# A change to a kernel

A Trainium2 kernel in raw Bass. Each change is traced through the code before it is run; then its result is given, and at the end why.

## The inputs

From the reference program:

~~~python
kernel_name = 'mk_adaln_ffn_d1_seqx_r4_e3c43f'
~~~

The reference program's inputs, by name, type and shape:

~~~text
x: float32 [16, 256, 512]
cond_2048: float32 [16, 512]
L0_cond_W_emb: float32 [512, 1024]
L0_cond_b_emb: float32 [1024]
L0_cond_g_norm: float32 [512]
L0_cond_W_qkv: float32 [512, 1536]
L0_cond_g_q: float32 [32]
L0_cond_g_k: float32 [32]
L0_cond_W_out: float32 [512, 512]
L0_ffn_w_fc: float32 [2048, 512]
L0_ffn_w_proj: float32 [512, 2048]
~~~

## The kernel

This version passes the check below. Parts that the changes do not touch are left out, as marked.

~~~python
from contextlib import ExitStack
import concourse.bass as bass
from concourse import mybir
F32 = mybir.dt.float32
F16 = mybir.dt.float16
BF16 = mybir.dt.bfloat16
ACT = mybir.ActivationFunctionType
ALU = mybir.AluOpType
AX = mybir.AxisListType.X
P = 128
B, N, D = 16, 256, 512
HEADS = 16
DH = D // HEADS
F = 4 * D
TT = N // P
KT = D // P
FT = F // P
HPG = P // DH
GROUPS = HEADS // HPG
QKV_W = 3 * D
# ... lines 21 to 23 left out
VW = DH + 1
# ... lines 25 to 27 left out
LO_Q, HI_Q, HI_K, LO_K = range(4)
V_SCALE = 16.0
WO_SCALE = 16.0
XN_SCALE = 16.0
XQ_SCALE = 16.0
WQ_SCALE = 64.0
# ... lines 34 to 67 left out
HSQ_AT = {2: (3,), 4: (4,), 5: (5,), 8: (6,), 9: (7,)}
SUMS_BEFORE = {0: [("h", n) for n in range(1, UNITS)] + [("q", 1)], 7: [("q", n) for n in range(2, 6)],
               10: [("q", n) for n in range(6, 8)]}
# ... lines 71 to 87 stand in the diff
def nth(b, per, k):
    return b * per + k
def tile_no(t):
    return TT - t
def live(b):
    return b is not None and not (isinstance(b, int) and b < 0)
def stages(i):
    if not isinstance(i, int):
        return i - 2, i - 1, i, i + 1, i + 2
    return tuple(b if 0 <= b < B else None for b in range(i - 2, i + 3))
def first(b):
    return isinstance(b, int) and b == 0
def filler(i, h):
    if isinstance(i, int) and i == 0 and h < len(SECOND_FILLER):
        return SECOND_FILLER[h]
    if isinstance(i, int) and i < 0:
        return FIRST_FILLER.get(h, [])
    if isinstance(i, int) and i == B - 1:
# ... lines 106 to 113 left out
def held(b):
    return isinstance(b, int) and b == 1
# ... lines 116 to 125 left out
def turn_uses(i):
    _, ffn, att, qkv, pre = stages(i)
# ... lines 128 to 139 left out
def adaln_ffn_kernel(nc, x, xT, condT, w_emb, b_emb, g_norm, g_qk, w_qkv, w_out, w_fcT, w_projT, out):
    with ExitStack() as ctx:
# ... lines 142 to 145 left out
        def sem(name):
            return ctx.enter_context(nc.semaphore(name))
        wq_hi = sb("wq_hi", [P, KT, QKV_W], F16)
        wq_lo = sb("wq_lo", [P, KT, QKV_W], F16)
        wo_hi = sb("wo_hi", [P, KT, D], F16)
        wo_lo = sb("wo_lo", [P, KT, D], F16)
        fc_t = sb("fc_t", [P, KT, F], F16)
        proj_t = sb("proj_t", [P, FT, D], F16)
        ident = sb("ident", [P, P])
# ... lines 155 to 157 left out
        cond_sb = sb("cond_sb", [P, KT, B])
        bemb_sb = sb("bemb_sb", [P, 2 * KT])
        gn_sb = sb("gn_sb", [P, KT])
        gqk_sb = sb("gqk_sb", [P, 2])
        g_k = sb("g_k", [P, 1])
        mod_a = sb("mod_a", [P, KT, B])
        mod_s = sb("mod_s", [P, KT, B])
        cur_a = sb("cur_a", [P, KT])
        cur_s = sb("cur_s", [P, KT])
# ... lines 167 to 169 left out
        inv = sb("inv", [P, 2])
# ... lines 171 to 183 left out
        rx_row = nc.dram_tensor("rx_row", (P, TT), F32).ap()
        rx_all = sb("rx_all", [P, N])
# ... lines 186 to 224 left out
        emb_raw = stk[:, :, :, :].rearrange("p h a n -> p (h a n)").bitcast(F32)
# ... lines 226 to 230 left out
        wq_raw = [fc_raw[:, 0:F], fc_raw[:, F:2 * F], hs_raw[:, 0:F]]
        wo_raw = fc_raw[:, 0:F]
        ffn_raw = [[proj_raw[:, 0:F], proj_raw[:, F:2 * F], hs_raw[:, F:2 * F], hg_raw[:, 0:F]],
                   [hq_raw[:, 0:F], hq_raw[:, F:2 * F], hs_raw[:, 0:F], hg_raw[:, F:2 * F]]]
        QB = [bank("QA"), bank("QB")]
        T = bank("T")
        FB = [bank("F0"), bank("F1")]
        YT = [T, FB[1]]
        SB = [bank("SA"), bank("SB")]
        PV = bank("PV")
        MB = [[FB[1], PV, QB[0], QB[1]]] * 2 + [[SB[0], PV, QB[0], QB[1]]] * 2
# ... lines 242 to 247 stand in the diff
        ld_fc = [sem(f"ld_fc{k}") for k in range(4)]
        ld_proj = [sem(f"ld_proj{k}") for k in range(4)]
# ... lines 250 to 252 left out
        ld_row = sem("ld_row")
        ld_all = sem("ld_all")
# ... lines 255 to 265 left out
        s_mod = sem("s_mod")
        s_gk = sem("s_gk")
# ... lines 268 to 273 stand in the diff
        s_tot = sem("s_tot")
        s_gam = sem("s_gam")
        s_thr = sem("s_thr")
        s_round = sem("s_round")
# ... lines 278 to 312 left out
        cur_s_r = sem("cur_s_r")
        msx_r = sem("msx_r")
        u_r = sem("u_r")
        xlo_r = sem("xlo_r")
# ... lines 317 to 329 left out
        rx_r = sem("rx_r")
# ... lines 331 to 356 left out
        def piece_bank(b, n):
            return SB[n - 2] if first(b) and n >= 2 else QB[n % 2]
        def maxima_bank(b, g, j):
            return (MB_FIRST if first(b) else MB)[g][j]
# ... lines 361 to 371 left out
        C_POOL = 7
        block = ctx.enter_context(nc.Block())
# ... lines 374 to 383 stand in the diff
                    sp.dma_start(ffn_raw[0][k], w_fcT[k * P:(k + 1) * P, :]).then_inc(ld_fc[k], 16)
# ... lines 385 to 391 stand in the diff
            def input_tokens(b):
# ... lines 393 to 398 stand in the diff
            def iteration(i):
                late, ffn, att, qkv, pre = stages(i)
                if pre is not None and not (isinstance(i, int) and i == 0):
                    input_tokens(pre)
                if isinstance(i, int) and i == -1:
                    fc_weights((0, 1))
                if first(att):
                    maxima_row(i, att)
                if pre is not None:
                    if live(pre - 1):
                        sp.wait_ge(xlo_r, nth(pre - 1, KT, KT))
                    sp.dma_start(xT_sb[:, :, :], xT[pre]).then_inc(ld_xT, 16)
                if isinstance(i, int) and i == -1:
                    fc_weights((2, 3))
                    sp.wait_ge(wq_l, 1)
                    sp.dma_start(wo_raw.rearrange("p (k n) -> p k n", k=KT),
                                 w_out.rearrange("(k p) n -> p k n", p=P)).then_inc(ld_wo, 16)
                    proj_weights(PROJ_ABS_ORDER)
                    input_tokens(pre + 1)
                if att is not None and not first(att):
                    maxima_row(i, att)
                if last(ffn):
                    sp.wait_ge(ssx_r, nth(ffn, TT, TT))
                    sp.dma_start(xtok[:, :, :], x_t[ffn]).then_inc(ld_last, 16)
                if late is not None:
                    if last(late):
                        for t in (1, 0):
                            sp.wait_ge(out_r, nth(late, TT, tile_no(t)))
                            sp.dma_start(out_t[late][:, t:t + 1, :], residue(late)[:, t:t + 1, :]).then_inc(st_out, 16)
                    else:
                        sp.wait_ge(out_r, nth(late, TT, TT))
                        sp.dma_start(out_t[late], xres[:, :, :]).then_inc(st_out, 16)
                if ffn is not None and not last(ffn):
                    if live(ffn - 1):
                        sp.wait_ge(st_out, nth(ffn - 1, 16, 16))
                    sp.dma_start(xres[:, :, :], x_t[ffn]).then_inc(ld_xres, 16)
# ... lines 435 to 442 stand in the diff
                        sp.wait_ge(s_done, nth(att, HEADS, HEADS))
                    else:
                        sp.wait_ge(emb_done, 1)
                    for j in range(HPG):
                        src, dst = slice(DH * j, DH * j + DH), slice(GROUPS * j, GROUPS * j + GROUPS)
                        for w in range(2):
                            sp.dma_start(stk[0:DH, dst, w, :], qkT[src, :, HI_Q + w, :]).then_inc(dma_stk[j], 16)
# ... lines 450 to 459 stand in the diff
            iteration(2)
            with sp.Fori(3, B - 2) as i:
# ... lines 462 to 464 left out
            sp.wait_ge(st_out, nth(B - 1, 16, 32))
        @block.gpsimd
        def _(pool):
            pool.memset(ones16[:, :], 1.0).then_inc(c_ones16, 1)
            pool.memset(ident[:, :], 0.0).then_inc(c_id, 1)
            pool.wait_ge(c_id, 1)
            pool.affine_select(out=ident[:, :], in_=ident[:, :], compare_op=ALU.not_equal, fill=1.0, base=0,
# ... lines 472 to 474 left out
            pool.memset(magic[:, :], MAGIC).then_inc(c_pool, 1)
            pool.memset(unmagic[:, :], -MAGIC).then_inc(c_pool, 1)
# ... lines 477 to 479 left out
            def first_weights():
                pool.wait_ge(emb_done, 1)
# ... lines 482 to 490 stand in the diff
                    for t in range(TT):
                        pool.wait_ge(var1_r, nth(ffn, TT, t + 1))
                        pool.tensor_tensor(rs1[:, t:t + 1], var1[:, t:t + 1], half[:, 0:1], ALU.pow
                                           ).then_inc(rs1_r, 1)
                def add_h(n):
# ... lines 496 to 498 left out
                    pool.tensor_tensor(acc[:, 0, :], hg[:, 0, :] if n == 1 else acc[:, 0, :], hg[:, n, :], ALU.add
                                       ).then_inc(sumh_r, 1)
                def add_q(n):
# ... lines 502 to 504 left out
                    pool.tensor_tensor(acc[:, 1, :], hq[:, 0, :] if n == 1 else acc[:, 1, :], hq[:, n, :], ALU.add
# ... lines 506 to 514 left out
                for h in range(HEADS):
# ... lines 516 to 521 left out
                    if h == rms_at(i) and pre is not None:
                        pool.wait_ge(msx_r, nth(pre, 1, 1))
# ... lines 524 to 534 left out
        def _(pe):
# ... lines 536 to 541 left out
            pe.wait_ge(ld_cond, 16)
            w_emb_sb = emb_raw.rearrange("p (k n) -> p k n", k=KT)
            for k in range(KT):
                pe.wait_ge(ld_emb[k], 16)
# ... lines 546 to 556 left out
            def weight_sums(w):
                pe.wait_ge(s_abs, 4 * (w + 1))
# ... lines 559 to 565 left out
            def split_mm(dst, x_hi, x_lo, w_hi, w_lo, first, last):
                pe.matmul(dst, x_hi, w_hi, start=first, stop=False)
                pe.matmul(dst, x_hi, w_lo, start=False, stop=False)
                return pe.matmul(dst, x_lo, w_hi, start=False, stop=last)
            def qkv_mm(dst, t, n, k):
                return split_mm(dst, xn_hi[:, k, t * P:(t + 1) * P], xn_lo[:, k, t * P:(t + 1) * P],
                                wq_hi[:, k, n * D:(n + 1) * D], wq_lo[:, k, n * D:(n + 1) * D],
                                k == 0, k == KT - 1)
            def first_pieces(n):
                t, w = PIECES[n]
                rows, cols = slice(t * P, (t + 1) * P), slice(w * D, (w + 1) * D)
                dst = piece_bank(0, n)[:, :]
                def low_input():
                    for k in range(KT):
                        pe.wait_ge(xlo_r, k + 1)
                        mm = pe.matmul(dst, xn_lo[:, k, rows], wq_hi[:, k, cols], start=False,
# ... lines 582 to 589 stand in the diff
                if n == 0:
                    keep_busy(SB[0], 4)
# ... lines 592 to 595 left out
                for k in range(KT):
                    pe.wait_ge(xhi_r, k + 1)
                    pe.matmul(dst, xn_hi[:, k, rows], wq_hi[:, k, cols], start=(k == 0), stop=False)
# ... lines 599 to 604 left out
            def iteration(i):
                late, ffn, att, qkv, pre = stages(i)
                def open_turn(use):
                    before = turn(i, use)
                    if not (isinstance(before, int) and before == 0):
# ... lines 610 to 616 stand in the diff
                    if k == KT - 1:
                        mm.then_inc(vproj_done, 1)
# ... lines 619 to 641 left out
                def group_max(g):
# ... lines 643 to 660 left out
                    for t in range(TT):
                        for j in range(HPG):
                            rows = slice(DH * j, DH * j + DH)
# ... lines 664 to 666 left out
                def scores(h):
                    if h < GROUPS:
                        pe.wait_ge(dma_stk[h], nth(att, 16 * ROW_COPIES, 16 * ROW_COPIES))
                    if h == 0:
                        pe.wait_ge(dma_m, nth(att, 16, 16))
                        if isinstance(att, int) and att == 0:
                            pe.wait_ge(s_ones, 1)
# ... lines 674 to 682 left out
                def values(h):
# ... lines 684 to 689 left out
                    for t in range(TT):
                        dst = PV[:, (t * HPG + j) * VW:(t * HPG + j + 1) * VW]
                        for k in range(TT):
                            ph = p_hi[:, h % (BEHIND + 1), k, t * P:(t + 1) * P]
                            pe.matmul(dst, ph, v_hi[:, k, h, :], start=(k == 0), stop=False)
                            pe.matmul(dst[:, 0:DH], ph, v_lo[:, k, h, :], start=False, stop=False)
                            mm = pe.matmul(dst, p_lo[:, h % (BEHIND + 1), k, t * P:(t + 1) * P], v_hi[:, k, h, :],
                                           start=False, stop=(k == TT - 1))
                    mm.then_inc(pv_done, 1)
                def heads_turn(g):
                    pe.wait_ge(o_r, nth(att, GROUPS, g + 1))
                    open_turn(("heads", g))
                    for t in range(TT):
                        mm = pe.transpose(T[:, t * P:(t + 1) * P], o_sb[:, g % 2, t, :], ident[:, :])
                    mm.then_inc(turned, 1)
                def between(item):
                    kind, n, c = item
                    if kind == "qkv" and qkv is not None:
                        t, w = PIECES[n]
                        if n == 0 and c == 0 and not first(qkv):
                            pe.wait_ge(xlo_r, nth(qkv, KT, KT))
                        if c == 0:
# ... lines 712 to 718 stand in the diff
                                pe.wait_ge(max_r, nth(att, HEADS, HEADS))
                        if first(qkv) and n < 2:
# ... lines 721 to 730 left out
                if ffn is not None:
                    pe.wait_ge(unturned, turn_base(i) - 1)
                    if isinstance(ffn, int) and ffn == 0:
                        pe.wait_ge(wo_h, 2)
# ... lines 735 to 765 left out
                for n in range(UNITS):
                    if ffn is not None:
# ... lines 768 to 778 left out
                        for m in range(2):
                            dst = FB[(n + 1) % 2][:, m * N:(m + 1) * N]
# ... lines 781 to 799 left out
                for h in range(HEADS):
# ... lines 801 to 830 left out
                    if kind == "rms" and pre is not None and early(pre):
                        pe.wait_ge(rx_r, nth(pre, 1, 1))
# ... lines 833 to 859 left out
        def _(act):
            def qkv_weights(ws):
                for w in ws:
                    act.wait_ge(ld_wq[w], 16)
                    act.activation(wq_hi[:, :, w * D:(w + 1) * D], wq_raw[w].rearrange("p (k n) -> p k n", k=KT),
                                   ACT.Identity, scale=WQ_SCALE).then_inc(wq_h, 1)
            def magnitudes(w, k):
                done = 4 * w + (PROJ_ABS_ORDER.index(k) if w else k)
                act.wait_ge((ld_fc, ld_proj)[w][k], 16)
                if done:
                    act.wait_ge(s_abs, done)
                act.activation(acc[:, :, :].rearrange("p s n -> p (s n)").bitcast(BF16), ffn_raw[w][k], ACT.Abs,
                               accum_out=parts[:, w, k:k + 1]).then_inc(s_abs, 1)
            def rounded(w, k):
                act.wait_ge(s_thr, 2 * (w + 1))
                act.wait_ge(s_abs, 4 * w + 4)
                act.activation(ffn_raw[w][k], ffn_raw[w][k], ACT.Identity, bias=magic[:, 0:1],
                               scale=inv[:, w:w + 1]).then_inc(s_round, 1)
            def signs(w, k):
# ... lines 879 to 885 stand in the diff
            def input_hi(b):
                act.wait_ge(cur_s_r, nth(b, 1, 1))
                if live(b - 1):
                    act.wait_ge(vproj_done, nth(b - 1, TT, TT))
                wait_scaled(act, b)
                for k in range(KT):
                    act.activation(xn_hi[:, k, :], u[:, k, :], ACT.Identity, bias=cur_s[:, k:k + 1]
                                   ).then_inc(xhi_r, 1)
            def input_squares(b):
                act.wait_ge(ld_xtok, nth(b, 16, 16))
                if live(b - 1):
                    act.wait_ge(msx_r, nth(b - 1, 1, 1))
                for t in range(TT):
                    if t or live(b - 1):
# ... lines 900 to 902 left out
            def iteration(i):
                late, ffn, att, qkv, pre = stages(i)
# ... lines 905 to 947 left out
                for h in range(HEADS):
                    if att is not None:
                        act.wait_ge(s_done, nth(att, HEADS, h + 1))
                        src = score_bank(att, h)[:, :]
                        act.activation(src, src, ACT.Exp, scale=LOGIT_SCALE).then_inc(p32_r, 1)
# ... lines 953 to 964 left out
                    if qkv is not None and h in square_at(qkv):
                        n = square_at(qkv)[h]
                        act.wait_ge(qk_done, nth(qkv, 4, n + 1))
                        if n >= 2 or live(qkv - 1):
# ... lines 969 to 972 left out
                    if held(pre) and h == 0:
                        input_squares(pre)
                    if isinstance(i, int) and i == -1 and h in FC_ABS_AT:
                        magnitudes(0, FC_ABS_AT[h])
                    if first(qkv) and h == FIRST_V_AT:
                        value_hi(qkv, 0)
                        value_hi(qkv, 1)
                    kind, n = turn_at(i).get(h, (None, 0))
# ... lines 981 to 986 stand in the diff
                        act.activation(qkT[:, :, (HI_Q, HI_K)[w], t * P:(t + 1) * P], T[:, :].rearrange("p (k n) -> p k n", k=KT),
                                       ACT.Identity, scale=g_k[:, 0:1] if w else 1.0).then_inc(qkhi_r, 1)
                    if kind == "heads" and att is not None:
                        heads_hi(i, att, n)
                    if isinstance(i, int) and i == 0 and h in SIGN_AT:
                        signs(*SIGN_AT[h])
                    if isinstance(i, int) and i == 0 and h in ACT_ROUND_AT:
                        rounded(0, ACT_ROUND_AT[h])
                if qkv is not None and not first(qkv):
# ... lines 996 to 998 left out
                if qkv is not None and not first(qkv):
                    value_hi(qkv, 1)
            def square_hidden(b, n):
                if live(b - 1) and n == 0:
                    act.wait_ge(sumq_r, nth(b - 1, UNITS - 1, UNITS - 1))
                act.activation(hq[:, n, :], hg[:, n, :], ACT.Square).then_inc(hsq_r, 1)
            def value_hi(b, t):
                act.wait_ge(vproj_done, nth(b, TT, t + 1))
                if live(b - 1):
# ... lines 1008 to 1010 left out
            def heads_hi(i, att, g):
                act.wait_ge(turned, turn(i, ("heads", g)) + 1)
                if live(att - 1) and g == 0:
# ... lines 1014 to 1026 stand in the diff
                dve.tensor_scalar(msx[:, :], ssx[:, :], 1.0 / D, EPS, ALU.mult, ALU.add).then_inc(msx_r, 1)
            dve.wait_ge(emb_done, 1)
            for n in range(2):
# ... lines 1030 to 1033 left out
            for k in range(KT):
                dve.tensor_scalar(mod_a[:, k, :], PV[:, k * B:(k + 1) * B], bemb_sb[:, k:k + 1],
                                  gn_sb[:, k:k + 1], ALU.add, ALU.mult).then_inc(s_mod, 1)
# ... lines 1037 to 1047 stand in the diff
                dve.tensor_scalar(ffn_raw[w][k], ffn_raw[w][k], inv[:, w:w + 1], MAGIC, ALU.mult, ALU.add
                                  ).then_inc(s_dround, 1)
            def fc_cut(k):
# ... lines 1051 to 1057 stand in the diff
            def magnitude(w):
                dve.wait_ge(s_tot, w + 1)
                dve.tensor_reduce(gam[:, w:w + 1], FB[w][:, 0:4], AX, ALU.add).then_inc(s_gam, 1)
                dve.wait_ge(s_gam, 2 * w + 1)
                dve.tensor_scalar(gam[:, w:w + 1], gam[:, w:w + 1], 1.0 / (D * F), None, ALU.mult
                                  ).then_inc(s_gam, 1)
                dve.wait_ge(s_gam, 2 * w + 2)
                dve.tensor_scalar(den[:, w:w + 1], gam[:, w:w + 1], EPS, None, ALU.add).then_inc(s_thr, 1)
# ... lines 1066 to 1082 stand in the diff
                dve.reciprocal(g_inv[:, :], gam[:, 0:1]).then_inc(s_gam, 1)
                dve.scalar_tensor_tensor(g_both[:, :], gam[:, 0:1], -1.0, gam[:, 1:2], ALU.mult, ALU.mult
                                         ).then_inc(s_gam, 1)
            def last_weights():
                dve.wait_ge(s_gam, 7)
            def input_lo(b, k):
                if k == 0:
                    dve.wait_ge(cur_s_r, nth(b, 1, 1))
                dve.wait_ge(xhi_r, nth(b, KT, k + 1))
                dve.scalar_tensor_tensor(xn_lo[:, k, :], u[:, k, :], cur_s[:, k:k + 1], xn_hi[:, k, :],
                                         ALU.add, ALU.subtract).then_inc(xlo_r, 1)
            def value_lo(b, t):
                dve.wait_ge(vhi_r, nth(b, TT, t + 1))
                dve.scalar_tensor_tensor(v_lo[:, t, :, :], QB[t][:, :].rearrange("p (h d) -> p h d", h=HEADS),
                                         V_SCALE / QKV_SCALE, v_hi[:, t, :, 0:DH], ALU.mult, ALU.subtract).then_inc(vlo_r, 1)
# ... lines 1098 to 1105 left out
            def norm_stats(b, t):
# ... lines 1107 to 1112 left out
                dve.tensor_scalar(var1[:, t:t + 1], mv[:, t, 1:2], 1.0 / XN_SCALE ** 2,
                                  EPS * (Y_SCALE / XN_SCALE) ** 2, ALU.mult, ALU.add).then_inc(var1_r, 1)
            def norm_bias(b, t):
                dve.wait_ge(rs1_r, nth(b, TT, t + 1))
                dve.scalar_tensor_tensor(nb1[:, t:t + 1], mv[:, t, 0:1], -1.0, rs1[:, t:t + 1],
                                         ALU.mult, ALU.mult).then_inc(nb1_r, 1)
            def y_lo(i, b, t):
                half_y = slice(t * P, (t + 1) * P)
                dve.wait_ge(yhi_r, nth(b, TT, t + 1))
                dve.tensor_tensor(yT_lo[:, :, half_y], YT[t][:, :].rearrange("p (k n) -> p k n", k=KT),
                                  yT_hi[:, :, half_y], ALU.subtract).then_inc(unturned, 1)
# ... lines 1124 to 1133 left out
            def heads_lo(att, g):
                dve.wait_ge(ohi_r, nth(att, GROUPS, g + 1))
                dve.tensor_tensor(oT_lo[:, g, :], T[:, 0:N], oT_hi[:, g, :], ALU.subtract).then_inc(unturned, 1)
            def result(b, t):
# ... lines 1138 to 1140 left out
                if t == 0 or live(b - 1):
                    dve.wait_ge(out_r, nth(b, TT, 1) if t == 0 else nth(b - 1, TT, TT))
                dve.scalar_tensor_tensor(res[:, :], colsum[:, :], c1[:, t:t + 1], FB[t][:, :],
                                         ALU.mult, ALU.subtract).then_inc(res_r, 1)
            def residual(b, t):
# ... lines 1146 to 1150 left out
                dve.scalar_tensor_tensor(residue(b)[:, t, :], res[:, :], c2[:, t:t + 1], residue(b)[:, t, :],
                                         ALU.mult, ALU.add).then_inc(out_r, 1)
            def add_squares(b, n):
                dve.wait_ge(hsq_r, nth(b, UNITS, n + 1))
                if n > 1:
                    dve.wait_ge(sumq_r, nth(b, UNITS - 1, n - 1))
                else:
# ... lines 1158 to 1163 stand in the diff
                dve.tensor_scalar(cur_a[:, :], mod_a[:, :, bass.ds(b, 1)].rearrange("p k o -> p (k o)"),
                                  XQ_SCALE, None, ALU.mult).then_inc(cur_a_r, 1)
            def scale_input(b, k):
                rx_by_t = rx_all[:, :].rearrange("q (p t) -> q t p", t=TT)
                if k == 0:
                    dve.wait_ge(ld_all, nth(b, 16, 0))
                    dve.wait_ge(cur_a_r, nth(b, 1, 1))
                    dve.wait_ge(ld_xT, nth(b, 16, 16))
                by_t = xT_sb[:, k, :].rearrange("q (t p) -> q t p", t=TT)
# ... lines 1173 to 1183 stand in the diff
                    if att is not None:
                        for k in ks:
# ... lines 1186 to 1204 left out
                    result(late, 0)
                if late is not None and last(ffn):
# ... lines 1207 to 1213 stand in the diff
                            input_lo(qkv, k)
                    if n == MAX_TURN_UNIT and att is not None:
                        dve.wait_ge(turned, turn(i, ("max", 0)) + 1)
                        if live(att - 1):
                            dve.wait_ge(dma_m, nth(att - 1, 16, 16))
# ... lines 1219 to 1230 stand in the diff
                                                 ALU.mult, ALU.subtract).then_inc(hlo_r, 1)
                    if last(ffn):
                        for k in TAIL_SUMS.get(n, ()):
                            add_squares(ffn, k)
                    if n == MSX_UNIT and pre is not None and not first(pre) and not held(pre) and not held(qkv):
                        mean_square(pre)
                if late is not None and not last(ffn):
                    residual(late, 0)
                for h in range(HEADS):
                    if att is not None and h % HPG == BEHIND - 1 and h > HPG:
                        heads_out(att, h // HPG - 1)
                    if att is not None:
                        dve.wait_ge(phi_r, nth(att, HEADS, h + 1))
                        if h > BEHIND or live(att - 1):
                            dve.wait_ge(pv_done, nth(att, HEADS, h - BEHIND) if h > BEHIND else
                                        nth(att - 1, HEADS, HEADS))
                        dve.tensor_tensor(p_lo[:, h % (BEHIND + 1), :, :],
                                          score_bank(att, h)[:, :].rearrange("p (k n) -> p k n", k=TT),
# ... lines 1249 to 1260 stand in the diff
                    if qkv is not None and h in square_at(qkv):
                        n = square_at(qkv)[h]
                        dve.wait_ge(qsq_r, nth(qkv, 4, n + 1))
                        if n >= 2 or live(qkv - 1):
                            dve.wait_ge(rqk_r, nth(qkv, 4, n - 1) if n >= 2 else nth(qkv - 1, 4, 3 + n))
                        dve.tensor_reduce(ssq[:, n % 2, :], sq[:, n % 2, :, :], AX, ALU.add).then_inc(ssq_r, 1)
                    if qkv is not None and h in norm_at(qkv):
                        n = norm_at(qkv)[h]
                        dve.wait_ge(rqk_r, nth(qkv, 4, n + 1))
                        dve.tensor_tensor(qkn[:, n % 2, :].rearrange("p (h d) -> p h d", h=HEADS),
                                          piece_bank(qkv, n)[:, :].rearrange("p (h d) -> p h d", h=HEADS),
                                          rqk[:, n % 2, :].unsqueeze(2).to_broadcast([P, HEADS, DH]), ALU.mult
                                          ).then_inc(qkn_r, 1)
                    if first(qkv) and h == FIRST_V_AT:
# ... lines 1275 to 1277 left out
                    if kind == "piece" and qkv is not None:
                        t, w = PIECES[n]
                        dve.wait_ge(qkhi_r, nth(qkv, 4, n + 1))
                        src = T[:, :].rearrange("p (k n) -> p k n", k=KT)
                        hi, lo = (qkT[:, :, s, t * P:(t + 1) * P] for s in ((HI_Q, LO_Q), (HI_K, LO_K))[w])
                        if w:
                            dve.scalar_tensor_tensor(lo, src, g_k[:, 0:1], hi, ALU.mult, ALU.subtract
                                                     ).then_inc(unturned, 1)
# ... lines 1286 to 1291 stand in the diff
                        for k in range(KT):
                            dve.scalar_tensor_tensor(u[:, k, :], xT_sb[:, k, :], cur_a[:, k:k + 1], T[:, 0:N],
                                                     ALU.mult, ALU.mult).then_inc(u_r if k < KT - 1 else unturned, 1)
                    if kind == "stats" and ffn is not None:
                        dve.wait_ge(turned, turn(i, ("stats", 0)) + 1)
                        if live(ffn - 1):
                            dve.wait_ge(c_r, nth(ffn - 1, 2, 2))
                        dve.tensor_scalar(st[:, :, :].rearrange("p s t -> p (s t)"), T[:, 0:2 * TT], 1.0 / F, None,
                                          ALU.mult).then_inc(unturned, 1)
                        dve.wait_ge(unturned, turn(i, ("stats", 0)) + 1)
                        dve.tensor_tensor(st2[:, :], st[:, 0, :], st[:, 0, :], ALU.mult).then_inc(st2_r, 1)
                        dve.wait_ge(st2_r, nth(ffn, 1, 1))
                        dve.scalar_tensor_tensor(var2[:, :], st[:, 1, :], EPS, st2[:, :], ALU.add, ALU.subtract
                                                 ).then_inc(var2_r, 1)
                    if h == FOLD_AT and ffn is not None:
                        dve.wait_ge(sumh_r, nth(ffn, UNITS - 1, UNITS - 1))
                        dve.wait_ge(sumq_r, nth(ffn, UNITS - 1, UNITS - 1))
                        dve.tensor_tensor(accf[:, :, :], acc[:, :, 0:N], acc[:, :, N:2 * N], ALU.add
                                          ).then_inc(fold_r, 1)
                    if pre is not None and not early(pre) and not held(pre) and h in SCALE_AT:
                        for k in SCALE_AT[h]:
                            scale_input(pre, k)
                    if h == STAT_AT and ffn is not None:
                        dve.wait_ge(rs2_r, nth(ffn, 1, 1))
# ... lines 1316 to 1322 stand in the diff
                        dve_round(*DVE_ROUND_AT[h])
                    if isinstance(i, int) and i == 0 and h == HEADS - 1:
# ... lines 1325 to 1332 left out
                if qkv is not None and not first(qkv):
# ... lines 1334 to 1336 left out
                if qkv is not None and not first(qkv):
                    value_lo(qkv, 1)
            run(dve, iteration, nothing, nothing, last_weights)
def kernel(x, cond_2048, L0_cond_W_emb, L0_cond_b_emb, L0_cond_g_norm, L0_cond_W_qkv, L0_cond_g_q, L0_cond_g_k,
# ... lines 1341 to 1347 left out
    inputs = {
# ... lines 1349 to 1354 left out
        "g_qk": np.stack([np.tile(np.asarray(g), HPG) for g in (L0_cond_g_q, L0_cond_g_k)], axis=1),
# ... lines 1356 to 1368 left out
~~~

## The check

Each version is built for the chip and then run in the instruction-level simulator with its race detector on. The run must end, and the outputs must be finite and agree with the reference within bounds. A version can fail by a data race, a semaphore race, a deadlock, NaN or inf, wrong values, a read of memory that it has not written, or a refusal by the build. The simulator fills memory that was never written with NaN and refuses most reads of bytes that still belong to an earlier tile.

## Change 1, to the kernel above

~~~diff
--- before.py
+++ after.py
@@ -71,17 +71,17 @@
 SUMS_AFTER_LOW = 3
 SCALE_AT = {12: (0, 1), 13: (2, 3)}
 MAGIC = 1.5 * 2.0 ** 23
-WO_ADD_AT, WO_LOW_AT = 0, 3
+WO_LOW_AT, G_K_AT = 2, 3
 FC_ABS_AT = {1: 0, 3: 1, 5: 2, 7: 3}
 PROJ_ABS_AT, PROJ_ABS_ORDER = {12: 0, 14: 1}, (0, 1, 3, 2)
-PROJ_SUM_AT = 2
-ACT_ROUND_AT = {0: 0, 1: 1}
+ACT_ROUND_AT = {0: 1}
 DVE_ROUND_AT = {0: (0, 2), 1: (0, 3), 4: (1, 0), 6: (1, 1), 9: (1, 2), 10: (1, 3)}
 DVE_ROUNDS = [DVE_ROUND_AT[h] for h in sorted(DVE_ROUND_AT)]
 FC_CUT_AT = {4: 0, 6: 1}
 SIGN_AT = {3: (0, 2), 4: (0, 3), 6: (1, 0), 8: (1, 1), 10: (1, 2), 12: (1, 3)}
 SIGNS = [SIGN_AT[h] for h in sorted(SIGN_AT)]
-WQ_LOW_UNIT, WQ_LOW_AT = {0: 0, 2: 1}, 2
+WQ_LOW_UNIT, WQ_LOW_AT = {0: (0, 0, KT), 2: (1, 0, KT // 2)}, {1: (1, KT // 2, KT), 2: (2, 0, KT)}
+WQ_LOW_DONE = (1, 3, 4)
 COLSUM_AT = {8: 0, 10: 1, 12: 2, 14: 3}
 def place(h):
     return h % HPG * GROUPS + h // HPG
@@ -242,6 +242,7 @@
         MB_FIRST = [[FB[1], PV, QB[0], QB[1]], [FB[0], T, SB[0], SB[1]]] * 2
         ld_cond = sem("ld_cond")
         ld_const = sem("ld_const")
+        ld_gqk = sem("ld_gqk")
         ld_emb = [sem(f"ld_emb{k}") for k in range(KT)]
         ld_wq = [sem(f"ld_wq{w}") for w in range(3)]
         ld_wo = sem("ld_wo")
@@ -268,6 +269,7 @@
         s_ones = sem("s_ones")
         wq_h = sem("wq_h")
         wq_l = sem("wq_l")
+        fc_round = sem("fc_round")
         wo_i = sem("wo_i")
         wo_h = sem("wo_h")
         s_abs = sem("s_abs")
@@ -374,10 +376,11 @@
         @block.sync
         def _(sp):
             for k in range(KT):
-                sp.dma_start(emb_raw[:, k * 2 * D:(k + 1) * 2 * D], w_emb[k * P:(k + 1) * P, :]).then_inc(ld_emb[k], 16)
+                sp.dma_start(emb_raw[:, k * 2 * D:(k + 1) * 2 * D], w_emb.rearrange("(p k) n -> k p n", k=KT)[k]
+                             ).then_inc(ld_emb[k], 16)
                 if k == 0:
-                    sp.dma_start(cond_sb[:, :, :], condT.rearrange("(k p) b -> p k b", p=P)).then_inc(ld_cond, 16)
-            for dst, src in ((bemb_sb[:, :], b_emb), (gn_sb[:, :], g_norm), (gqk_sb[:, :], g_qk)):
+                    sp.dma_start(cond_sb[:, :, :], condT.rearrange("(p k) b -> p k b", k=KT)).then_inc(ld_cond, 16)
+            for dst, src in ((bemb_sb[:, :], b_emb), (gn_sb[:, :], g_norm)):
                 sp.dma_start(dst, src).then_inc(ld_const, 16)
             def fc_weights(ks):
                 for k in ks:
@@ -385,7 +388,7 @@
             def proj_weights(ks):
                 for k in ks:
                     if k == 2:
-                        sp.wait_ge(wq_l, 3)
+                        sp.wait_ge(wq_l, WQ_LOW_DONE[2])
                     sp.dma_start(ffn_raw[1][k].rearrange("p (k n) -> p k n", k=KT),
                                  w_projT[k * KT * P:(k + 1) * KT * P, :].rearrange("(k p) n -> p k n", p=P)
                                  ).then_inc(ld_proj[k], 16)
@@ -393,6 +396,9 @@
                 if live(b - 1):
                     sp.wait_ge(ssx_r, nth(b - 1, TT, TT))
                 sp.dma_start(xtok[:, :, :], x_t[b]).then_inc(ld_xtok, 16)
+            def spread_rms(b):
+                sp.wait_ge(ld_row, nth(b, 16, 0))
+                sp.dma_start(rx_all[:, :], rx_row.rearrange("p t -> (p t)").partition_broadcast(P)).then_inc(ld_all, 16)
             def maxima_row(i, att):
                 sp.wait_ge(unturned, turn(i, ("max", 0)) + 1)
                 sp.dma_start(stk[MROW:MROW + 1, :, 0, :], mrow[0:HEADS, :]).then_inc(dma_m, 16)
@@ -435,8 +441,8 @@
                 if pre is not None and not early(pre):
                     sp.wait_ge(rx_r, nth(pre, 1, 1))
                     sp.dma_start(rx_row, rx[:, :]).then_inc(ld_row, 16)
-                    sp.wait_ge(ld_row, nth(pre, 16, 0))
-                    sp.dma_start(rx_all[:, :], rx_row.rearrange("p t -> (p t)").partition_broadcast(P)).then_inc(ld_all, 16)
+                    if not held(pre):
+                        spread_rms(pre)
                 if qkv is not None:
                     sp.wait_ge(unturned, turn(i, ("piece", 3)) + 1)
                     if att is not None:
@@ -450,10 +456,13 @@
                         for c, lead in ((1, LO_Q), (2, HI_Q)):
                             sp.dma_start(stk[DH * c:DH * c + DH, dst, :, :], qkT[src, :, lead:lead + 3:2, :]
                                          ).then_inc(dma_stk[j], 16)
+                if held(pre):
+                    spread_rms(pre)
             iteration(-2)
             for w in range(3):
                 sp.dma_start(wq_raw[w].rearrange("p (k n) -> p k n", k=KT),
                              w_qkv[:, w * D:(w + 1) * D].rearrange("(k p) n -> p k n", p=P)).then_inc(ld_wq[w], 16)
+            sp.dma_start(gqk_sb[:, :], g_qk).then_inc(ld_gqk, 16)
             iteration(-1)
             iteration(0)
             iteration(1)
@@ -482,9 +491,17 @@
                 pool.wait_ge(rqk_r, 4)
                 pool.wait_ge(rx_r, 2)
                 pool.memset(stk[MROW:STACK_ROWS, :, 1, :], 1.0).then_inc(s_ones, 1)
+                pool.wait_ge(ld_wo, 16)
+                for k in range(KT):
+                    blk = wo_raw[:, k * D + k * P:k * D + (k + 1) * P]
+                    pool.tensor_tensor(blk, blk, ident[:, :], ALU.add).then_inc(wo_i, 1)
                 pool.wait_ge(wo_i, KT)
                 pool.tensor_scalar(wo_hi[:, :, :].rearrange("p k n -> p (k n)"), wo_raw, WO_SCALE, None, ALU.mult
                                    ).then_inc(wo_h, 1)
+                pool.wait_ge(s_thr, 2)
+                pool.wait_ge(s_abs, 4)
+                pool.tensor_scalar(ffn_raw[0][0], ffn_raw[0][0], inv[:, 0:1], MAGIC, ALU.mult, ALU.add
+                                   ).then_inc(fc_round, 1)
             def iteration(i):
                 late, ffn, att, qkv, pre = stages(i)
                 if ffn is not None:
@@ -582,8 +599,10 @@
                                        stop=(n == 0 and k == KT - 1))
                     return mm
                 def low_weight():
-                    pe.wait_ge(wq_l, w + 1)
+                    pe.wait_ge(wq_l, WQ_LOW_DONE[w] - w)
                     for k in range(KT):
+                        if k == KT // 2:
+                            pe.wait_ge(wq_l, WQ_LOW_DONE[w])
                         mm = pe.matmul(dst, xn_hi[:, k, rows], wq_lo[:, k, cols], start=False,
                                        stop=(n == 1 and k == KT - 1))
                     return mm
@@ -610,7 +629,7 @@
                         pe.wait_ge(unturned, before)
                 def value_proj(t, k):
                     if k == 0 and first(qkv):
-                        pe.wait_ge(wq_l, 3)
+                        pe.wait_ge(wq_l, WQ_LOW_DONE[2])
                     if k == 0:
                         pe.wait_ge(qkn_r, nth(qkv, 4, (1 if first(qkv) else 3) + t))
                     mm = qkv_mm(QB[t][:, :], t, 2, k)
@@ -712,7 +731,7 @@
                             if first(qkv) and n < 2:
                                 pass
                             elif first(qkv):
-                                pe.wait_ge(wq_l, w + 1)
+                                pe.wait_ge(wq_l, WQ_LOW_DONE[w])
                             elif n >= 2:
                                 pe.wait_ge(qkn_r, nth(qkv, 4, n - 1))
                             elif att is not None:
@@ -879,7 +898,7 @@
                 if (w, k) in DVE_ROUNDS:
                     act.wait_ge(s_dround, DVE_ROUNDS.index((w, k)) + 1)
                 else:
-                    act.wait_ge(s_round, k + 1)
+                    act.wait_ge((fc_round, s_round)[k], 1)
                 if w:
                     act.wait_ge(s_fcut, k // 2 + 1)
                 act.activation(ternary_rows(w, k), ffn_raw[w][k], ACT.Sign, bias=unmagic[:, 0:1]).then_inc(s_sign, 1)
@@ -981,6 +1000,8 @@
                     if kind == "piece" and qkv is not None:
                         t, w = PIECES[n]
                         act.wait_ge(turned, turn(i, ("piece", n)) + 1)
+                        if n == 1 and first(qkv):
+                            act.wait_ge(s_gk, 1)
                         if n == 0 and live(qkv - 1):
                             for j in range(HPG):
                                 act.wait_ge(dma_stk[j], nth(qkv - 1, 16 * ROW_COPIES, 16 * ROW_COPIES))
@@ -1014,13 +1035,11 @@
                     act.wait_ge(y_done, nth(att - 1, TT, TT))
                 act.activation(oT_hi[:, g, :], T[:, 0:N], ACT.Copy).then_inc(ohi_r, 1)
             act.preload_act_table(ACT.Exp)
-            act.wait_ge(s_gk, 1)
             run(act, iteration, lambda: qkv_weights((0,)), nothing, lambda: act.wait_ge(s_gam, 7))
         @block.vector
         def _(dve):
-            dve.wait_ge(ld_const, 48)
+            dve.wait_ge(ld_const, 32)
             dve.wait_ge(c_pool, C_POOL)
-            dve.tensor_tensor(g_k[:, :], gqk_sb[:, 0:1], gqk_sb[:, 1:2], ALU.mult).then_inc(s_gk, 1)
             dve.tensor_scalar(bemb_sb[:, 0:KT], bemb_sb[:, 0:KT], 1.0, None, ALU.add).then_inc(s_bemb, 1)
             def mean_square(b):
                 dve.wait_ge(ssx_r, nth(b, TT, TT))
@@ -1037,11 +1056,12 @@
                 dve.tensor_scalar(mod_s[:, k, :], PV[:, (KT + k) * B:(KT + k + 1) * B],
                                   bemb_sb[:, KT + k:KT + k + 1], None, ALU.add).then_inc(s_mod, 1)
             dve.wait_ge(s_mod, 2 * KT)
-            def wq_low(w):
+            def wq_low(w, k0, k1):
                 dve.wait_ge(wq_h, w + 1)
-                dve.scalar_tensor_tensor(wq_lo[:, :, w * D:(w + 1) * D], wq_raw[w].rearrange("p (k n) -> p k n", k=KT),
-                                         WQ_SCALE, wq_hi[:, :, w * D:(w + 1) * D], ALU.mult, ALU.subtract
-                                         ).then_inc(wq_l, 1)
+                rows, cols = slice(k0, k1), slice(w * D, (w + 1) * D)
+                dve.scalar_tensor_tensor(wq_lo[:, rows, cols],
+                                         wq_raw[w].rearrange("p (k n) -> p k n", k=KT)[:, rows, :], WQ_SCALE,
+                                         wq_hi[:, rows, cols], ALU.mult, ALU.subtract).then_inc(wq_l, 1)
             def dve_round(w, k):
                 dve.wait_ge(s_thr, 2 * (w + 1))
                 dve.wait_ge(s_abs, 4 * w + 4)
@@ -1051,7 +1071,7 @@
                 dst = ternary_rows(0, k)
                 if k == 0:
                     dve.wait_ge(wo_h, 2)
-                dve.wait_ge(s_round, k + 1)
+                dve.wait_ge((fc_round, s_round)[k], 1)
                 dve.tensor_scalar(dst, ffn_raw[0][k], MAGIC, 1.0, ALU.subtract, ALU.min).then_inc(s_cut, 1)
                 dve.wait_ge(s_cut, k + 1)
                 dve.tensor_scalar(dst, dst, -1.0, None, ALU.max).then_inc(s_fcut, 1)
@@ -1066,17 +1086,11 @@
                 dve.wait_ge(s_thr, 2 * w + 1)
                 dve.reciprocal(inv[:, w:w + 1], den[:, w:w + 1]).then_inc(s_thr, 1)
                 dve.wait_ge(s_thr, 2 * w + 2)
-            def out_weights(step):
-                if step == "add":
-                    dve.wait_ge(ld_wo, 16)
-                    for k in range(KT):
-                        blk = wo_raw[:, k * D + k * P:k * D + (k + 1) * P]
-                        dve.tensor_tensor(blk, blk, ident[:, :], ALU.add).then_inc(wo_i, 1)
-                if step == "lo":
-                    dve.wait_ge(wo_h, 1)
-                    dve.scalar_tensor_tensor(wo_lo[:, :, :].rearrange("p k n -> p (k n)"), wo_raw, WO_SCALE,
-                                             wo_hi[:, :, :].rearrange("p k n -> p (k n)"), ALU.mult, ALU.subtract
-                                             ).then_inc(wo_h, 1)
+            def out_weights_lo():
+                dve.wait_ge(wo_h, 1)
+                dve.scalar_tensor_tensor(wo_lo[:, :, :].rearrange("p k n -> p (k n)"), wo_raw, WO_SCALE,
+                                         wo_hi[:, :, :].rearrange("p k n -> p (k n)"), ALU.mult, ALU.subtract
+                                         ).then_inc(wo_h, 1)
             def proj_magnitude():
                 magnitude(1)
                 dve.tensor_scalar(g_fc16[:, :], gam[:, 0:1], 1.0 / XN_SCALE, None, ALU.mult).then_inc(s_gam, 1)
@@ -1158,6 +1172,11 @@
                     dve.wait_ge(fold_r, nth(b - 1, 1, 1))
                 dve.tensor_tensor(acc[:, 1, :], hq[:, 0, :] if n == 1 else acc[:, 1, :], hq[:, n, :], ALU.add
                                   ).then_inc(sumq_r, 1)
+            def input_shift(b):
+                if live(b - 1):
+                    dve.wait_ge(xlo_r, nth(b - 1, KT, KT))
+                dve.tensor_scalar(cur_s[:, :], mod_s[:, :, bass.ds(b, 1)].rearrange("p k o -> p (k o)"),
+                                  XQ_SCALE, None, ALU.mult).then_inc(cur_s_r, 1)
             def input_gain(b):
                 if live(b - 1):
                     wait_scaled(dve, b - 1)
@@ -1173,11 +1192,8 @@
                 dve.scalar_tensor_tensor(by_t, by_t, cur_a[:, k:k + 1], rx_by_t, ALU.mult, ALU.mult).then_inc(u_r, 1)
             def iteration(i):
                 late, ffn, att, qkv, pre = stages(i)
-                if qkv is not None:
-                    if live(qkv - 1):
-                        dve.wait_ge(xlo_r, nth(qkv - 1, KT, KT))
-                    dve.tensor_scalar(cur_s[:, :], mod_s[:, :, bass.ds(qkv, 1)].rearrange("p k o -> p (k o)"),
-                                      XQ_SCALE, None, ALU.mult).then_inc(cur_s_r, 1)
+                if qkv is not None and not first(qkv):
+                    input_shift(qkv)
                 if pre is not None and not held(qkv):
                     input_gain(pre)
                 def maxes(ks):
@@ -1207,7 +1223,7 @@
                     residual(late, 0)
                 for n in range(UNITS):
                     if isinstance(i, int) and i == -1 and n in WQ_LOW_UNIT:
-                        wq_low(WQ_LOW_UNIT[n])
+                        wq_low(*WQ_LOW_UNIT[n])
                     maxes(MAX_BEFORE_LOW[n])
                     if n == INPUT_LOW_UNIT and qkv is not None and not (isinstance(i, int) and i == 0):
                         for k in range(KT):
@@ -1219,12 +1235,13 @@
                         dve.tensor_scalar(mrow[0:HEADS, :], T[0:HEADS, 0:N], -1.0, None, ALU.mult
                                           ).then_inc(unturned, 1)
                     if n == MAX_TURN_UNIT and held(qkv):
+                        magnitude(0)
+                        proj_magnitude()
                         for k in range(KT):
                             scale_input(qkv, k)
                         input_gain(pre)
                         for k in range(KT):
                             input_lo(qkv, k)
-                        magnitude(0)
                     if ffn is not None:
                         dve.wait_ge(hhi_r, nth(ffn, UNITS, n + 1))
                         dve.scalar_tensor_tensor(hs[:, 1, n, :], hg[:, n, :], g_inv[:, 0:1], hs[:, 0, n, :],
@@ -1249,12 +1266,12 @@
                                           p_hi[:, h % (BEHIND + 1), :, :], ALU.subtract).then_inc(plo_r, 1)
                     if held(pre) and h == FIRST_MSX_AT or held(qkv) and h == SECOND_MSX_AT:
                         mean_square(pre)
-                    if isinstance(i, int) and i == 0 and h == PROJ_SUM_AT:
-                        proj_magnitude()
-                    if isinstance(i, int) and i == 0 and h == WO_ADD_AT:
-                        out_weights("add")
-                    if isinstance(i, int) and i == -1 and h == WQ_LOW_AT:
-                        wq_low(2)
+                    if isinstance(i, int) and i == -1 and h in WQ_LOW_AT:
+                        wq_low(*WQ_LOW_AT[h])
+                    if isinstance(i, int) and i == -1 and h == G_K_AT:
+                        dve.wait_ge(ld_gqk, 16)
+                        dve.tensor_tensor(g_k[:, :], gqk_sb[:, 0:1], gqk_sb[:, 1:2], ALU.mult).then_inc(s_gk, 1)
+                        dve.wait_ge(s_gk, 1)
                     kind, n = turn_at(i).get(h, (None, 0))
                     if kind == "heads" and att is not None:
                         heads_lo(att, n)
@@ -1286,6 +1303,7 @@
                         else:
                             dve.tensor_tensor(lo, src, hi, ALU.subtract).then_inc(unturned, 1)
                     if kind == "rms" and pre is not None and early(pre):
+                        input_shift(pre)
                         dve.wait_ge(turned, turn(i, ("rms", 0)) + 1)
                         dve.wait_ge(cur_a_r, nth(pre, 1, 1))
                         dve.wait_ge(ld_xT, nth(pre, 16, 16))
@@ -1316,7 +1334,7 @@
                         dve.tensor_scalar(c1[:, :], st[:, 0, :], g_inv[:, 0:1], None, ALU.mult).then_inc(c_r, 1)
                         dve.tensor_scalar(c2[:, :], rs2[:, :], g_both[:, 0:1], None, ALU.mult).then_inc(c_r, 1)
                     if isinstance(i, int) and i == 0 and h == WO_LOW_AT:
-                        out_weights("lo")
+                        out_weights_lo()
                     if isinstance(i, int) and i == 0 and h in FC_CUT_AT:
                         fc_cut(FC_CUT_AT[h])
                     if isinstance(i, int) and i == 0 and h in DVE_ROUND_AT:
~~~

### Trace

1. Hunks in order.
- Constants: `WO_LOW_AT` 2, `G_K_AT` 3, `ACT_ROUND_AT = {0: 1}`, four `wq_low` pieces, `WQ_LOW_DONE = (1, 3, 4)`; `WO_ADD_AT` and `PROJ_SUM_AT` go.
- New semaphores `ld_gqk`, `fc_round`.
- SP: `w_emb` and `condT` loaded as "(p k)"; `gqk_sb` leaves the `ld_const` loop; `proj_weights` waits `wq_l` 4; `spread_rms` deferred for `held(pre)`; `gqk_sb` loaded after `ld_wq`.
- Pool `first_weights`: identity add on `wo_raw` (`ld_wo`, `wo_i`); rounding of `ffn_raw[0][0]` (`s_thr`, `s_abs`, `fc_round`).
- PE: three `wq_l` waits renumbered.
- ACT: `signs` wait changed; `s_gk` wait moved to piece 1 of batch 0.
- DVE: `ld_const` 32; `g_k` moved; `wq_low` by rows; `fc_cut` wait; `out_weights_lo`; `input_shift` factored out and called in the "rms" turn; `magnitude(0)` and `proj_magnitude()` placed at `MAX_TURN_UNIT`.

2. Do the two "(p k)" loads agree? With KT = 4, `w_emb` chunk k puts row 4p+k on partition p, and `cond_sb[p, k, :]` holds `condT` row 4p+k. Both operands share the permutation and the contraction covers all 512 rows once. `ld_const` gets two DMAs, 16 + 16 = 32, matching the new wait.

3. `wq_l` by hand at i = -1. Unit 0: w0, rows 0:4, value 1. Unit 2: w1, rows 0:2, value 2. h = 1: w1, rows 2:4, value 3. h = 2: w2, value 4. `low_weight` for w = 0 waits 1 − 0 = 1, then 1. For w = 1 it waits 3 − 1 = 2 before k = 0, 1 and 3 before k = 2, 3. `value_proj` waits 4. `ffn_raw[1][2]` is `hs_raw[:, 0:F]`, the same bytes as `wq_raw[2]`, and its load now waits 4, the last read. `wo_raw` equals `wq_raw[0]` and keeps `wq_l` 1. Can the later arrival of value 3 stall DVE? Between unit 2 and h = 1 DVE would have to wait on piece 1 from PE; `square_at` and `norm_at` are left out, but within one h the `wq_low` call precedes the `qsq_r` and `rqk_r` waits.

4. `g_k`. DVE writes it at i = -1, h = 3 after `ld_gqk` 16. SP issues that DMA right after `iteration(-2)`, before anything of iteration -1. ACT reads `g_k` only when w = 1 and waits `s_gk` at `n == 1 and first(qkv)`. `PIECES` is left out. `low_weight` for w = 1 with `stop=(n == 1 ...)` fits n = 1 being the first key piece, and for n = 3 the wait has already passed. DVE's own read in the "piece" branch is behind `dve.wait_ge(s_gk, 1)` at h = 3, or behind `qkhi_r` 2, which follows ACT's wait. A cycle needs piece turn 1 at h < 3; `turn_at` is left out.

5. `cur_s`. Does `early(pre)` equal batch 0 only? SP defers under `not early(pre)` and then tests `held(pre)` (b = 1), so batch 1 is not early. `cur_s_r` counts: 1 at i = -2 (rms turn), skipped at i = -1, 2 at i = 0, 3 at i = 1, 16 at qkv = 15. These equal `nth(b, 1, 1)` = b + 1. The overwrite for b = 1 waits `xlo_r` 4, which follows `xhi_r` 4, so both readers are done. The write for b = 0 follows `dve.wait_ge(s_mod, 2 * KT)`.

6. `spread_rms(1)` at i = -1. `scale_input(1, 0)` runs at i = 0, `MAX_TURN_UNIT`, waiting `ld_all` `nth(1, 16, 0)` = 16. The DMA now follows the `stk` copies, which wait for `unturned` at piece 3 of i = -1, a DVE increment of the earlier iteration. `ld_row` 16 still guards the read of `rx_row`. No cycle forms.

7. Pool's identity add. Operands `wo_raw` and `ident` are in SBUF, legal for GpSimd. `ld_wo` 16 precedes the four adds, which touch disjoint blocks, and `wo_i` 4 precedes the scale into `wo_hi`. `ident` was written by Pool's `affine_select`; its increment is left out. The Trainium skill, "GPSIMD Engine Reference", warns that consecutive Pool instructions are no barrier between Q7 cores when one reads partitions another wrote; here core k reads its own 16 partitions of `ident`. Many semaphore-guarded Pool steps and `emb_done` also lie between.

8. Pool's rounding of `ffn_raw[0][0]`. These bytes may alias `wo_raw`, since both are F wide raw areas. `ffn_raw[0][0]` is `proj_raw[:, 0:F]` and `wo_raw` is `fc_raw[:, 0:F]`, so they differ. The load is ordered through `s_abs` 4 (ACT read after `ld_fc[0]`), and `inv[:, 0:1]` through `s_thr` 2. The value is x·inv + MAGIC, the formula of `dve_round`, in fp32. `fc_cut(0)` waits `fc_round` 1; `fc_cut(1)` waits `s_round` 1, whose only increment is `rounded(0, 1)` at h = 0. `SIGN_AT` entries are all in `DVE_ROUNDS`, so the `(fc_round, s_round)[k]` branch of `signs` is never reached.

9. Can Pool blocking on `s_thr` 2 deadlock? `s_thr` 2 comes from `magnitude(0)` at i = 0, `MAX_TURN_UNIT`. DVE there needs PE's max turn and `weight_sums(0)`. At i = 0, `ffn` and `late` are None, so Pool has no FFN work ahead. PE's wait on `s_ones` is met before the new block. DVE's waits on Pool at i = 0 (`rqk_r`, `wo_h`, `fc_round`) sit in the head loop, after the unit loop. `first_weights` waits `rqk_r` 4 and `rx_r` 2, so it runs after Pool's iteration -1 work. The printed lines show no cycle.

10. `proj_magnitude()` moved ahead of `scale_input` and `input_lo`. It waits `s_tot` 2, needing PE's `weight_sums(1)` and `s_abs` 8. The question is whether PE issues `weight_sums(1)` before a wait on `xlo_r` 8 for batch 1, which DVE now gives only afterwards. In `between`, that wait stands at qkv piece 0. The placement of `weight_sums(1)` and of ACT's last `magnitudes(1, ·)` calls is left out; `PROJ_ABS_AT` puts two at h = 12, 14. ACT's `input_hi(1)` waits on scaling, also now later. The PE and ACT hunks do not move these calls, so their order cannot be read here. `magnitude(1)` reads `FB[1][:, 0:4]`, a bank used for maxima of batch 0 in `MB_FIRST`; an earlier read only shortens its exposure to later writers. `s_gam` counts stay 2, 4, then 7, and `s_thr` 2, then 4.

11. `WO_LOW_AT` 2 waits `wo_h` 1, given by Pool before its `s_thr` wait; `fc_cut(0)` at h = 4 waits `wo_h` 2 and finds it met.

12. Weighing. No printed line yields a certain fault. The open places are a cycle in step 10 and the turn position in step 4, both resting on unseen lines. The riskiest new access is Pool's in-place write of `ffn_raw[0][0]`, closed by `pool.wait_ge(s_abs, 4)` and `pool.wait_ge(s_thr, 2)` before it and `fc_round` after. The forecast is a pass, with deadlock next most likely.

Verdict before the run: it passes the check (chance of passing: 66 in 100).

### Result

The version failed with a data race.

~~~text
RaceCondition: Serialization hazard (Pool instruction with Q7 core 0 writing SBUF partitions 96-111 then Pool instruction with Q7 core 6 writing SBUF partitions 96-111): the earlier instruction is Pool instruction #21 and engine Pool is only synchronized with Pool instructions through #20 when the current instruction issues; two Q7 cores both reading, or both writing, the same 16 SBUF partitions at the same time can corrupt data and hang the Pool engine (seen on trn2 hardware). Make the Pool engine wait for the earlier instruction's completion before it issues the current one.
Earlier instruction:
I-349 :  PL Memset wait:S[rx_r]>=2 out=[dt.float16@stk_set+786688:[[8192, 1], [512, 16], [1, 256]]] mode=Const constant=15360  update:S[s_ones]++1
Current instruction:
I-351 :  PL TensorTensor wait:S[ld_wo]>=16 out=[dt.float32@fc_t_set:[[4096, 128], [1, 128]]] in=[dt.float32@fc_t_set:[[4096, 128], [1, 128]], dt.float32@ident_set:[[128, 128], [1, 128]]] op=AluOpType.add  update:S[wo_i]++1
~~~

## Trying a fix

The message pairs two Pool instructions. The earlier, I-349, is the `memset` of `stk[MROW:STACK_ROWS, :, 1, :]`: offset 786688 over a row of 8192 is partition 96, so Q7 core 0, counted from the operand's start, serves 96-111. The current, I-351, is the first add into `wo_raw`, which starts at partition 0, so core 6 serves 96-111. Between them stands only `pool.wait_ge(ld_wo, 16)`, a DMA count that says nothing of the memset. Before the change the next Pool compute waited for `wo_i`, raised by DVE after `phi_r` of head 0, which PE's `s_ones` wait puts behind the memset. Moving the adds to Pool removed that path. The repair needs a Pool wait on `s_ones`, before the first add. The later Pool operands printed in `first_weights` all start at partition 0.

~~~diff
--- before.py
+++ after.py
@@ -492,4 +492,5 @@
                 pool.wait_ge(rx_r, 2)
                 pool.memset(stk[MROW:STACK_ROWS, :, 1, :], 1.0).then_inc(s_ones, 1)
+                pool.wait_ge(s_ones, 1)
                 pool.wait_ge(ld_wo, 16)
                 for k in range(KT):
~~~

`s_ones` is raised by the memset itself, so the wait ends once its core 0 is done, and no other engine has to act for it; it adds no cycle. All later adds and scalings follow it in Pool's order. The remaining risk is a second fault hidden behind this one, such as a cycle from the earlier `proj_magnitude()` or from the `s_thr` wait on Pool, which rests on left-out lines. A pass is likely. Chance of passing: 88 in 100.

The patched version passed the check.

The run confirms that `pool.wait_ge(s_ones, 1)` removes the reported race, and the check finds no second fault behind it; the patched version was not run on a chip. The wait does not end when core 0 alone is done, as the try says: an instruction completes only when all eight cores have signalled, idle ones included. The patch cures the fault and keeps every hunk of the change. No other printed place needs mending. The path before the change, through PE and `phi_r`, rests partly on left-out lines.

## Why change 1 failed

The rule comes from the message: two Q7 cores must not both write, or both read, the same 16 partitions at once. The Trainium skill, "GPSIMD Engine Reference", says that consecutive Pool instructions are no barrier between cores. Before the change `pool.wait_ge(wo_i, KT)` protected these lines, through a chain partly left out. The message reports corruption and hangs on trn2; a chip was not run.

The trace in hindsight. Step 7 went wrong. It cited the warning about Q7 cores and closed it with "here core k reads its own 16 partitions of `ident`". It tested only the producer of an operand and never the add's predecessor on Pool, the memset printed directly above it. It did not consider that instructions on different tensors can clash, or that a core's "own 16 partitions" is not a fixed map, since the cores are counted from the operand's start partition.

The printed code showed the opening: a memset over part of the partitions, then an add over 128, with `s_ones` awaited in the printed lines only by PE. The value of `MROW` is left out; the offset in the message shows that it is 96. Step 9 touched `s_ones` only for deadlock. Step 12 repeated the miss: it named the in-place write of `ffn_raw[0][0]` as the riskiest new access and did not weigh the adds.

The other counts recount correctly: `ld_const` 32, `wq_l` 1 to 4, `cur_s_r` b + 1. The cycles suspected in steps 4 and 10 do not occur in the simulator: the patched version keeps those lines and ends.

To carry over. When work is moved onto Pool, check each new instruction against the Pool instructions before and after it that no wait orders. Count the Q7 cores from each operand's start partition. If two different cores both write, or both read, the same 16 partitions, the later instruction needs a wait or an explicit drain that puts it after the earlier one's completion, even when the tensors differ. The same holds when one core reads bytes that another core wrote.
